# A change to a kernel

A Trainium2 kernel in raw Bass. Each change is traced through the code before it is run; then its result is given, and at the end why.

## The inputs

From the reference program:

~~~python
kernel_name = 'mk_perceiver_d1_seqx_r2_d00bf1'
~~~

The reference program's inputs, by name, type and shape:

~~~text
x: float32 [1, 512, 512]
ctx_1024: float32 [1, 8192, 512]
L0_xattn_Wq: float32 [512, 512]
L0_xattn_bq: float32 [512]
L0_xattn_Wk: float32 [512, 512]
L0_xattn_bk: float32 [512]
L0_xattn_Wv: float32 [512, 512]
L0_xattn_bv: float32 [512]
L0_xattn_Wo: float32 [512, 512]
L0_xattn_bo: float32 [512]
L0_attn_W_Q: float32 [512, 512]
L0_attn_W_K: float32 [512, 512]
L0_attn_W_V: float32 [512, 512]
L0_attn_W_O: float32 [512, 512]
L0_attn_q_ln_w: float32 [32]
L0_attn_q_ln_b: float32 [32]
L0_attn_k_ln_w: float32 [32]
L0_attn_k_ln_b: float32 [32]
L0_attn_sparse_W_V: float32 [16, 32, 128]
L0_attn_sparse_W_O: float32 [16, 128, 32]
L0_ffn_Wg: float32 [512, 8]
L0_ffn_W1: float32 [8, 512, 1024]
L0_ffn_b1: float32 [8, 1024]
L0_ffn_W2: float32 [8, 1024, 512]
L0_ffn_b2: float32 [8, 512]
~~~

## The kernel

This version passes the check below. Parts that the changes do not touch are left out, as marked.

~~~python
from contextlib import ExitStack
import concourse.bass as bass
from concourse import mybir
F32 = mybir.dt.float32
F32R = mybir.dt.float32r
BF16 = mybir.dt.bfloat16
U32 = mybir.dt.uint32
ALU = mybir.AluOpType
ACT = mybir.ActivationFunctionType
AX = mybir.AxisListType
P = 128
D = 512
DC = D // P
N = 512
NT = N // P
M = 8192
CH = 512
NCH = M // CH
KT = CH // P
H = 16
HD = D // H
HG = P // HD
G = H // HG
SCALE = HD ** -0.5
EPS = 1e-5
KEEP = 128
TOPM = 128
E = 8
FF = 1024
# ... lines 30 to 35 stand in the diff
ITEMS = ([("k", 0), ("k", 1)]
         + [item for m in range(BLOCKS - 1)
            for item in (("k", 2 * m + 2), ("k", 2 * m + 3), ("v", 2 * m), ("v", 2 * m + 1))]
# ... lines 39 to 42 left out
def f32(ap):
    return ap.bitcast(F32)
def allocators(nc, stack, tag):
    def sb(name, shape, dt=F32):
        return stack.enter_context(nc.sbuf_tensor(f"{tag}_{name}", shape, dt))
    def pb(name, shape, dt=F32):
        return stack.enter_context(nc.psum_tensor(f"{tag}_{name}", shape, dt))
    def sem(name):
        return stack.enter_context(nc.semaphore(f"{tag}_{name}"))
    return sb, pb, sem
def split_product(pe, out, a, b, last=True, first=True):
    n = len(a)
    for i in range(n):
        (ah, al), (bh, bl) = a[i], b[i]
        pe.matmul(out, ah, bh, start=(first and i == 0), stop=False)
        pe.matmul(out, ah, bl, start=False, stop=False)
        mm = pe.matmul(out, al, bh, start=False, stop=(last and i == n - 1))
    return mm
def split_chunk(pool, c, i):
# ... lines 62 to 64 left out
    if i >= RING:
        pool.wait_ge(c.s_out, 4 * (i - RING + 1))
    pool.tensor_copy(c.hi[b], raw[:, :, :]).then_inc(c.s_hi, 1)
# ... lines 68 to 75 stand in the diff
        std = sb("std", [P, NT])
        rstd = sb("rstd", [P, NT])
        h = sb("h", [P, NT, D])
        hT = sb("hT", [P, DC, N])
        tp = [pb(f"tp{i}", [P, N]) for i in range(2)]
        qp = [pb(f"qp{i}", [P, N]) for i in range(2)]
        x_in, wq_in, wk_in, wv_in, small_in = (sem(n) for n in ("x_in", "wq_in", "wk_in", "wv_in", "small_in"))
        s_const, s_ident = sem("const"), sem("ident")
        s_stats, s_var, s_std, s_rstd, s_h = sem("stats"), sem("var"), sem("std"), sem("rstd"), sem("h")
        s_tp, s_hT, s_q, s_qT, s_qhi, s_qlo, s_whi, s_wlo = (
            sem(n) for n in ("tp", "hT", "q", "qT", "qhi", "qlo", "whi", "wlo"))
        block = stack.enter_context(nc.Block())
        @block.sync
        def _(sp):
            def weights(name):
                return c.dram[name].rearrange("(k p) o -> p k o", p=P)
            sp.dma_start(c.x[:, :, :], c.dram["x"].rearrange("(t p) d -> p t d", p=P)).then_inc(x_in, 16)
            sp.dma_start(w_raw["wq"][:, :, :], weights("WqT")).then_inc(wq_in, 16)
            sp.dma_start(c.raw[0][:, :, :], c.dram["ctx"][0]).then_inc(c.ctx_in[0], 16)
            sp.dma_start(w_raw["wk"][:, :, :], weights("WkT")).then_inc(wk_in, 16)
            sp.dma_start(w_raw["wv"][:, :, :], weights("WvT")).then_inc(wv_in, 16)
            sp.wait_ge(c.s_lo, 1)
            sp.dma_start(c.raw[1][:, :, :], c.dram["ctx"][1]).then_inc(c.ctx_in[1], 16)
            sp.wait_ge(small_in, 64)
        @block.gpsimd
        def _(pool):
            pool.memset(c.ident[:, :], 0.0).then_inc(s_ident, 1)
            pool.wait_ge(s_ident, 1)
            pool.affine_select(out=c.ident[:, :], in_=c.ident[:, :], compare_op=ALU.not_equal, fill=1.0,
                               base=0, pattern=[[-1, P]], channel_multiplier=1).then_inc(s_ident, 1)
            pool.memset(c.ones[:, :], 1.0).then_inc(s_const, 1)
            pool.memset(c.one_row[:, :], 1.0).then_inc(s_const, 1)
            pool.wait_ge(s_const, 2)
            split_chunk(pool, c, 0)
            pool.wait_ge(s_whi, 2)
            pool.tensor_tensor(c.wv_lo[:, :, :], w_raw["wv"][:, :, :], f32(c.wv_hi[:, :, :]), ALU.subtract).then_inc(s_const, 1)
            split_chunk(pool, c, 1)
# ... lines 113 to 149 left out
        def _(pe):
            pe.wait_ge(s_ident, 2)
            pe.wait_ge(s_h, NT)
            for k in range(DC):
# ... lines 154 to 157 left out
                mm.then_inc(s_tp, 1)
            pe.wait_ge(wq_in, 16)
            pe.wait_ge(s_hT, DC)
            for g in range(G):
                if g >= 2:
                    pe.wait_ge(s_qT, g - 1)
                for k in range(DC):
                    mm = pe.matmul(qp[g % 2][:, :], w_raw["wq"][:, k, g * P:(g + 1) * P], hT[:, k, :],
# ... lines 166 to 169 left out
            for g in range(G):
                if g >= 2:
                    pe.wait_ge(c.k_lo_done, g - 1)
                split_product(pe, c.proj[g % 2][:, :],
                              [(c.wk_hi[:, k, g * P:(g + 1) * P], c.wk_lo[:, k, g * P:(g + 1) * P]) for k in range(DC)],
                              [(c.hi[0][:, k, :], c.lo[0][:, k, :]) for k in range(DC)]).then_inc(c.s_out, 1)
def layer_norm(dve, x, h, stats, mv, std, rstd, s_stats, s_var, s_std, s_rstd, s_h):
    for t in range(NT):
        dve.bn_stats(stats[:, t, :], x[:, t, :]).then_inc(s_stats, 1)
    for t in range(NT):
        dve.wait_ge(s_stats, t + 1)
        dve.bn_aggr(mv[:, t, :], stats[:, t, :]).then_inc(s_stats, 1)
    dve.wait_ge(s_stats, 2 * NT)
    dve.tensor_scalar(std[:, :], mv[:, :, 1], EPS, None, ALU.add).then_inc(s_var, 1)
# ... lines 184 to 186 left out
    for t in range(NT):
        dve.tensor_scalar(h[:, t, :], x[:, t, :], mv[:, t, 0:1], rstd[:, t:t + 1],
                          ALU.subtract, ALU.mult).then_inc(s_h, 1)
def project_context(nc, c):
    STEPS = BLOCKS * PER_BLOCK
    AHEAD = 4
# ... lines 193 to 196 left out
    def count(kind, o):
# ... lines 198 to 207 left out
    with ExitStack() as stack:
        sb, pb, sem = allocators(nc, stack, "ctx")
        hi, lo, k_hi, k_lo, proj = c.hi, c.lo, c.k_hi, c.k_lo, c.proj
# ... lines 211 to 214 left out
        best = sb("best", [P, H * NT, BLOCKS])
        dif = pb("dif", [P, 2 * CH])
        tot = [pb(f"tot{i}", [P, 2 * CH]) for i in range(2)]
        s_out, k_hi_done, k_lo_done = c.s_out, c.k_hi_done, c.k_lo_done
        v_done, s_pair, s_dif, s_size, s_tot, s_max, s_best, s_stack = (
            sem(n) for n in ("v_done", "pair", "dif", "size", "tot", "max", "best", "stack"))
# ... lines 221 to 226 stand in the diff
            return m, r // (2 * NT), r // 2 % NT, r % 2
        @block.sync
        def _(sp):
            def load(i):
                sp.wait_ge(c.s_lo, i - 1)
                sp.dma_start(c.raw[i % 2][:, :, :], c.dram["ctx"][ITEMS[i][1]]).then_inc(c.ctx_in[i % 2], 16)
            load(2)
            for o in range(4 * len(ITEMS)):
                kind, n = ITEMS[o // 4]
                at = o % 4
# ... lines 237 to 241 left out
                if kind == "k":
                    sp.wait_ge(k_hi_done, count("k", o + 1))
# ... lines 244 to 276 left out
        def _(pe):
            def project(o, part):
                kind, n = ITEMS[o // 4]
                b, at, out = o // 4 % RING, o % 4, proj[o % 2][:, :]
# ... lines 281 to 289 left out
                if kind == "k":
                    first = [(c.wk_hi[:, k, cols], c.wk_lo[:, k, cols]) for k in ks]
# ... lines 292 to 378 left out
        src, dst = part[HD * j:HD * j + HD, :, :], stacks[HD * place:HD * place + HD, j::HG, :]
# ... lines 380 to 386 left out
    s_set, s_turned = sem("set"), sem("turned")
    @block.vector
    def _(dve):
        flat = best[:, :, :].rearrange("p h t -> p (h t)")
        parts = shift[:, MROW:].rearrange("p (i two) -> p i two", two=2)
        dve.memset(shift[:, 0:MROW], 0.0).then_inc(s_set, 1)
        dve.tensor_scalar(shift_hi[:, :], flat, -1.0, None, ALU.mult).then_inc(s_set, 1)
        dve.wait_ge(s_set, 2)
        dve.tensor_copy(parts[:, :, 0], f32(shift_hi[:, :])).then_inc(s_set, 1)
        dve.scalar_tensor_tensor(out=parts[:, :, 1], in0=flat, scalar=-1.0, in1=f32(shift_hi[:, :]),
                                 op0=ALU.mult, op1=ALU.subtract).then_inc(s_set, 1)
        for h in range(0, H, 2):
            dve.wait_ge(s_turned, h + 1)
            dve.tensor_copy(c.stacks[MROW:MROW + 2, h, :], rows[h % 4][MROW:MROW + 2, :]).then_inc(s_row[0], 1)
    @block.scalar
    def _(act):
        for h in range(1, H, 2):
            act.wait_ge(s_turned, h + 1)
            act.activation(c.stacks[MROW:MROW + 2, h, :], rows[h % 4][MROW:MROW + 2, :], ACT.Copy).then_inc(s_row[1], 1)
    @block.tensor
    def _(pe):
        pe.wait_ge(s_set, 4)
        for h in range(H):
            if h >= 4:
                pe.wait_ge(s_row[h % 2], h // 2 - 1)
            for t in range(NT):
                i = h * NT + t
                mm = pe.transpose(rows[h % 4][0:MROW + 2, t * P:(t + 1) * P], shift[:, 2 * i:2 * i + MROW + 2], c.ident[:, :])
            mm.then_inc(s_turned, 1)
        for half in range(2):
            pe.wait_ge(s_row[half], H // 2)
def attend_context(nc, c):
    CHUNKS = 3
    BODY = CHUNKS * KT
    TILES = NCH * KT
    LOOPS = NCH // CHUNKS
    REST = TILES - LOOPS * BODY
    RING = UNIT = BODY // 2
# ... lines 425 to 429 left out
    with ExitStack() as stack:
        sb, pb, sem = allocators(nc, stack, "att")
# ... lines 432 to 441 left out
        s_ones, s_sc, s_exp, s_pv, s_add, s_sum, s_whole = (
            sem(n) for n in ("ones", "sc", "exp", "pv", "add", "sum", "whole"))
# ... lines 444 to 447 left out
        block = stack.enter_context(nc.Block())
        rows = [sc[i // 2][:, i % 2 * N:i % 2 * N + N] for i in range(4)]
        maximum_rows(nc, block, c, sem, c.neg, shift, shift_hi, rows, s_row)
        @block.gpsimd
        def _(pool):
            for b in range(CHUNKS):
                pool.memset(f32(kst[b][MROW:MROW + 2, :, :]), 1.0).then_inc(s_ones, 1)
# ... lines 455 to 561 left out
        def _(dve):
            def add(g, i, u):
# ... lines 564 to 576 left out
            def normalise(g):
# ... lines 578 to 581 left out
                dve.tensor_tensor(c.aoT[:, g, :], whole[:, :], rs[:, :], ALU.mult).then_inc(s_norm, 1)
                dve.wait_ge(s_norm, g + 1)
                dve.tensor_scalar(c.aoT[:, g, :], c.aoT[:, g, :], c.bv[:, g:g + 1], None, ALU.add).then_inc(s_out, 1)
            for g in range(G):
# ... lines 586 to 589 left out
                with dve.Fori(1, LOOPS) as i:
                    for u in range(BODY):
                        add(g, i, u)
                for u in range(TILES - REST, TILES):
                    add(g, 0, u)
                dve.wait_ge(s_pv, TILES * (g + 1))
                if g:
                    dve.wait_ge(s_norm, g)
# ... lines 598 to 611 stand in the diff
            sem(n) for n in ("mm", "x", "stats", "var", "std", "h", "tp", "hT"))
        block = stack.enter_context(nc.Block())
        @block.tensor
        def _(pe):
            pe.wait_ge(w_in, 16)
            for t in range(NT):
                if bias is not None:
                    pe.matmul(acc[t][:, :], c.one_row[:, :], bias, start=True, stop=False)
                for k in range(DC):
                    mm = pe.matmul(acc[t][:, :], srcT[:, k, t * P:(t + 1) * P], w[:, k, :],
# ... lines 622 to 627 left out
            mm.then_inc(s_tp, 1)
# ... lines 629 to 650 left out
        def _(act):
            for t in range(NT):
                act.wait_ge(s_var, t + 1)
                act.activation(std[:, t:t + 1], std[:, t:t + 1], ACT.Sqrt).then_inc(s_std, 1)
            act.wait_ge(s_tp, 1)
            for k in range(DC // 2, DC):
                act.activation(hT[:, k, :], tp[:, k, :], ACT.Copy).then_inc(s_hT, 1)
            act.wait_ge(s_hT, DC // 2)
# ... lines 659 to 664 left out
def self_projections(nc, c):
    with ExitStack() as stack:
        sb, pb, sem = allocators(nc, stack, "sp")
        total = sb("total", [P, NT * H])
        mean = sb("mean", [P, NT * H])
        spread = sb("spread", [P, NT * H])
# ... lines 671 to 675 left out
        hi = sb("hi", [P, G, N], F32R)
# ... lines 677 to 680 left out
        s_raw, s_cen, s_sq, s_var, s_std, s_nrm, s_tp, s_full, s_hi, s_lo, s_v, s_val, s_ones = (
            sem(n) for n in ("raw", "cen", "sq", "var", "std", "nrm", "tp", "full", "hi", "lo", "v", "val", "ones"))
        s_copy_act, s_copy_dve, s_copy_dma = sem("copy_act"), sem("copy_dve"), sem("copy_dma")
        s_step = sem("step")
        block = stack.enter_context(nc.Block())
# ... lines 686 to 688 left out
        def wide(ap):
            return ap[:, :].unsqueeze(2).broadcast_to([P, NT * H, HD])
        @block.sync
        def _(sp):
            for n, (stacks, second_hi, _, _) in enumerate(KINDS):
                sp.wait_ge(s_hi, G * (n + 1))
                stack_copies(sp, stacks, f32(hi[:, :, :]), second_hi, s_copy_dma)
            sp.wait_ge(s_copy_dma, 16 * 2 * HG)
# ... lines 697 to 729 left out
            def step(instruction):
                nonlocal steps
                steps += 1
                instruction.then_inc(s_step, 1)
                dve.wait_ge(s_step, steps)
# ... lines 735 to 807 left out
        def _(pool):
            pool.memset(f32(c.skst[MROW:MROW + 2, :, :]), 1.0).then_inc(s_ones, 1)
            pool.wait_ge(s_ones, 1)
def self_attend(nc, c):
    STEPS = HG * NT
    LEAD = STEPS + NT
    with ExitStack() as stack:
        sb, pb, sem = allocators(nc, stack, "sa")
# ... lines 816 to 820 left out
        rows = pb("rows", [P, N])
# ... lines 822 to 824 left out
        s_full, s_max, s_set, s_hi, s_parts, s_t, s_row, s_sc, s_exp, s_pv, s_rs, s_out = (
            sem(n) for n in ("full", "max", "set", "hi", "parts", "t", "row", "sc", "exp", "pv", "rs", "out"))
        block = stack.enter_context(nc.Block())
        @block.tensor
        def _(pe):
# ... lines 830 to 849 left out
            def weighted(T):
# ... lines 851 to 858 left out
                for j in range(HG):
                    at = slice(HD * j, HD * j + HD)
# ... lines 861 to 894 left out
        def _(dve):
            parts = shift[:, MROW:].rearrange("p (i two) -> p i two", two=2)
            dve.memset(shift[:, 0:MROW], 0.0).then_inc(s_set, 1)
            def normalise(g):
# ... lines 899 to 903 left out
                dve.tensor_tensor(c.aoT[:, g, :], o[:, :], rs[:, :], ALU.mult).then_inc(s_out, 1)
            for h in range(H):
                for i in range(NT * h, NT * h + NT):
                    dve.wait_ge(s_full, i + 1)
                    dve.tensor_reduce(c.neg[:, h, i % NT:i % NT + 1], full[i % 2][:, :], AX.X, ALU.max).then_inc(s_max, 1)
                at = slice(NT * h, NT * h + NT)
                best = c.neg[:, h, :]
                dve.wait_ge(s_max, NT * (h + 1))
                dve.tensor_scalar(shift_hi[:, at], best, -1.0, None, ALU.mult).then_inc(s_hi, 1)
                dve.wait_ge(s_hi, h + 1)
                dve.tensor_copy(parts[:, at, 0], f32(shift_hi[:, at])).then_inc(s_parts, 1)
                dve.scalar_tensor_tensor(out=parts[:, at, 1], in0=best, scalar=-1.0, in1=f32(shift_hi[:, at]),
                                         op0=ALU.mult, op1=ALU.subtract).then_inc(s_parts, 1)
                if h % HG == 2 and h // HG >= 2:
                    normalise(h // HG - 2)
            for g in (G - 2, G - 1):
                normalise(g)
            dve.wait_ge(s_out, G)
# ... lines 922 to 929 stand in the diff
        bo = sb("bo", [P, HG, HD])
        flat = sb("flat", [P, G, N])
        z = sb("z", [P, 2, N])
        left = sb("left", [P, 2, N])
        top = sb("top", [P, 2, 8])
        zs = sb("zs", [P, 2, N])
        zp = [pb(f"zp{i}", [P, N]) for i in range(2)]
        yp = [pb(f"yp{g}", [P, N]) for g in range(G)]
# ... lines 938 to 943 stand in the diff
            dst = flat[HD * i:HD * i + HD, :, :].rearrange("d b (t g j) -> d b t g j", g=G, j=HG)[:, :, :, :, j]
            src = c.aoT[HD * j:HD * j + HD, :, :].rearrange("d g (b i t) -> d b i t g", i=HG, t=rows_per_block)[:, :, i, :, :]
            return dst, src
        @block.sync
        def _(sp):
            for j in range(HG):
# ... lines 950 to 960 stand in the diff
                pool.tensor_copy(bo[rows, :, :], om[rows, :].unsqueeze(1).broadcast_to([64, HG, HD])).then_inc(s_bo, 1)
                pool.wait_ge(s_bo, 3 * half + 1)
                pool.affine_select(out=bo[rows, :, :], in_=bo[rows, :, :], compare_op=ALU.is_ge, fill=0.0, base=0,
                                   pattern=[[-H, HG], [0, HD]], channel_multiplier=1).then_inc(s_bo, 1)
                pool.wait_ge(s_bo, 3 * half + 2)
                pool.affine_select(out=bo[rows, :, :], in_=bo[rows, :, :], compare_op=ALU.is_ge, fill=0.0, base=H - 1,
                                   pattern=[[H, HG], [0, HD]], channel_multiplier=-1).then_inc(s_bo, 1)
            pool.wait_ge(s_bo, 6)
        @block.vector
        def _(dve):
            dve.wait_ge(w_in, 16 * 3 * HG)
            dve.tensor_reduce(vm[:, :], wv[:, :, :], AX.X, ALU.add).then_inc(s_vm, 1)
            dve.tensor_reduce(om[:, :], wo[:, :, :], AX.X, ALU.add).then_inc(s_om, 1)
            dve.wait_ge(s_om, 1)
            dve.tensor_scalar(om[:, :], om[:, :], 1.0 / TOPM, None, ALU.mult).then_inc(s_om, 1)
            dve.wait_ge(s_vm, 1)
            dve.wait_ge(s_zero, 1)
            for j in range(HG):
                rows = slice(HD * j, HD * j + HD)
# ... lines 980 to 1004 left out
        def _(pe):
# ... lines 1006 to 1013 left out
            for g in range(G):
                pe.wait_ge(s_zs, g // 2 + 1)
                rows = slice(64 * (g % 2), 64 * (g % 2) + 64)
                pe.matmul(yp[g][:, :], bo[rows, :, :].rearrange("p j d -> p (j d)"), zs[rows, g // 2, :],
                          start=True, stop=True).then_inc(s_y, 1)
        @block.scalar
        def _(act):
            for j in range(HG // 2):
# ... lines 1022 to 1028 stand in the diff
                act.wait_ge(s_y, g + 1)
                act.activation(c.yT[:, g, :], yp[g][:, :], ACT.Copy).then_inc(s_yT, 1)
            act.wait_ge(s_yT, G)
def route(nc, c):
    with ExitStack() as stack:
        sb, pb, sem = allocators(nc, stack, "rt")
# ... lines 1035 to 1040 stand in the diff
        ri = sb("ri", [P, NT])
        prob = sb("prob", [P, NT, E])
# ... lines 1043 to 1059 stand in the diff
            sp.dma_start(wg[:, :, :], c.dram["Wg"].rearrange("(k p) e -> p k e", p=P)).then_inc(w_in, 16)
            sp.dma_start(b2[:, :], c.dram["b2"]).then_inc(w_in, 16)
            sp.dma_start(c.b1[:, :, :], c.dram["b1"]).then_inc(w_in, 16)
            sp.wait_ge(w_in, 48)
# ... lines 1064 to 1070 stand in the diff
            for t in range(NT):
# ... lines 1072 to 1087 stand in the diff
            act.activation(scT[:, :], tp[0:E, :], ACT.Copy).then_inc(s_scT, 1)
        @block.vector
        def _(dve):
            steps = 0
            def step(instruction):
                nonlocal steps
                steps += 1
                instruction.then_inc(s_step, 1)
# ... lines 1096 to 1103 stand in the diff
            dve.wait_ge(s_exp, 1)
            step(dve.tensor_reduce(su[:, :], ex[:, :, :], AX.X, ALU.add))
            step(dve.reciprocal(ri[:, :], su[:, :]))
            step(dve.tensor_tensor(prob[:, :, :], ex[:, :, :], wide(ri[:, :]), ALU.mult))
            for t in range(NT):
# ... lines 1109 to 1229 stand in the diff
        c.ident = sb("ident", [P, P])
        c.ones = sb("ones", [P, HD])
        c.one_row = sb("one_row", [1, P])
        c.x = sb("x", [P, NT, D])
        c.hT = sb("hT", [P, DC, N])
        c.bq, c.bk, c.bv = sb("bq", [P, DC]), sb("bk", [P, DC]), sb("bv", [P, DC])
        c.bo = sb("bo", [1, D])
        c.neg = sb("neg", [P, H, NT])
        c.stacks = sb("stacks", [P, H, N], F32R)
        with ExitStack() as first:
            sb, pb, sem = allocators(nc, first, "f")
# ... lines 1241 to 1252 left out
                sem(n) for n in ("hi", "lo", "out", "k_hi_done", "k_lo_done"))
            prepare(nc, c)
            project_context(nc, c)
        with ExitStack() as own:
            sb, pb, sem = allocators(nc, own, "o")
            c.swoT = sb("swoT", [P, DC, D])
            c.aoT = sb("aoT", [P, G, N])
            c.yT = sb("yT", [P, G, N])
            c.wo_in, c.sq_in, c.sk_in, c.sv_in, c.so_in, c.aff_in = (
                sem(n) for n in ("wo_in", "sq_in", "sk_in", "sv_in", "so_in", "aff_in"))
            with ExitStack() as attention:
                sb, pb, sem = allocators(nc, attention, "a")
                c.swqT, c.swkT, c.swvT = (sb(n, [P, DC, D]) for n in ("swqT", "swkT", "swvT"))
                c.aff = sb("aff", [P, 4])
                c.woT = sb("woT", [P, DC, D])
                attend_context(nc, c)
                add_and_normalise(nc, c, "xo", c.aoT, c.woT, c.wo_in, c.hT, bias=c.bo[:, :])
                c.skst = sb("skst", [STK + 2, H, N], F32R)
                c.sval = sb("sval", [P, NT, D])
                self_projections(nc, c)
# ... lines 1273 to 1288 stand in the diff
    import numpy as _np
    import concourse.bacc as _bacc
    from concourse import mybir as _mybir
# ... lines 1292 to 1311 left out
    dram = {n: nc.dram_tensor(f"in_{n}", v.shape, _mybir.dt.from_np(v.dtype), kind="ExternalInput").ap()
            for n, v in arrays.items()}
    dram["out"] = nc.dram_tensor("out_0", (N, D), F32, kind="ExternalOutput").ap()
# ... lines 1315 to 1317 left out
~~~

## The check

Each version is built for the chip and then run in the instruction-level simulator with its race detector on. The run must end, and the outputs must be finite and agree with the reference within bounds. A version can fail by a data race, a semaphore race, a deadlock, NaN or inf, wrong values, a read of memory that it has not written, or a refusal by the build. The simulator fills memory that was never written with NaN and refuses most reads of bytes that still belong to an earlier tile.

## Change 1, to the kernel above

~~~diff
--- before.py
+++ after.py
@@ -30,6 +30,9 @@
 FC = FF // P
 NEG = -3.0e38
 STK = 3 * HD
+SPILL = 7
+AHEAD = 3
+XIN = 4
 RING = 3
 BLOCKS = NCH // 2
 PER_BLOCK = G * NT * 2
@@ -68,8 +71,12 @@
     pool.wait_ge(c.s_hi, i + 1)
     pool.tensor_tensor(c.lo[b], raw[:, :, :], f32(c.hi[b]), ALU.subtract).then_inc(c.s_lo, 1)
 def prepare(nc, c):
+    c.spent = []
     with ExitStack() as stack:
-        sb, pb, sem = allocators(nc, stack, "prep")
+        sb, pb, _ = allocators(nc, stack, "prep")
+        def sem(name):
+            c.spent.append(nc.alloc_semaphore(name=f"prep_{name}"))
+            return c.spent[-1]
         w_raw = {n: sb(f"{n}_raw", [P, DC, D]) for n in ("wq", "wk", "wv")}
         stats = sb("stats", [P, NT, 6])
         mv = sb("mv", [P, NT, 2])
@@ -221,6 +228,7 @@
         k_hi_out = [[sem(f"k_hi_out{b}{w}") for w in range(2)] for b in range(2)]
         k_lo_out = [sem(f"k_lo_out{w}") for w in range(2)]
         v_out = [sem(f"v_out{w}") for w in range(2)]
+        nc.clear_and_free_semaphores(c.spent)
         block = stack.enter_context(nc.Block())
         def place(i):
             m, r = divmod(i, PER_BLOCK)
@@ -598,14 +606,14 @@
                 dve.tensor_copy(whole[:, :], o[:, :]).then_inc(s_whole, 1)
             normalise(G - 1)
             dve.wait_ge(s_out, G)
-def add_and_normalise(nc, c, name, srcT, w, w_in, hT, bias=None):
+def add_and_normalise(nc, c, name, srcT, w, w_in, hT, bias=None, h=None):
     with ExitStack() as stack:
         sb, pb, sem = allocators(nc, stack, name)
         stats = sb("stats", [P, NT, 6])
         mv = sb("mv", [P, NT, 2])
         std = sb("std", [P, NT])
         rstd = sb("rstd", [P, NT])
-        h = sb("h", [P, NT, D])
+        h = sb("h", [P, NT, D]) if h is None else h
         acc = [pb(f"acc{t}", [P, D]) for t in range(NT)]
         tp = pb("tp", [P, DC, N])
         s_mm, s_x, s_stats, s_var, s_std, s_h, s_tp, s_hT = (
@@ -922,8 +930,9 @@
 def sparse_mix(nc, c):
     with ExitStack() as stack:
         sb, pb, sem = allocators(nc, stack, "mix")
-        wv = c.raw1[:, 0:H * TOPM // FF, :].rearrange("p k (h m) -> p (k h) m", m=TOPM)
-        wo = c.raw2[:, 0:HD * TOPM // D, :].rearrange("p k (d m) -> p (k d) m", m=TOPM)
+        wv = c.w1[AHEAD - 1][:, 0:H * TOPM // FF, :].rearrange("p k (h m) -> p (k h) m", m=TOPM)
+        wo = c.w2[AHEAD - 1][:, 0:HD * TOPM // D, :].rearrange("p k (d m) -> p (k d) m", m=TOPM)
+        blank = sb("blank", [P, D])
         vm = sb("vm", [P, H])
         om = sb("om", [P, HD])
         bv = sb("bv", [P, HG * H])
@@ -938,6 +947,7 @@
         w_in, s_zero, s_vm, s_om, s_bv, s_bo, s_zp, s_z, s_zs, s_y, s_yT = (
             sem(n) for n in ("w_in", "zero", "vm", "om", "bv", "bo", "zp", "z", "zs", "y", "yT"))
         s_top, s_left, s_flat_act, s_flat_dve = sem("top"), sem("left"), sem("flat_act"), sem("flat_dve")
+        s_blank, s_wiped = sem("blank"), sem("wiped")
         block = stack.enter_context(nc.Block())
         def regroup(j, i):
             rows_per_block = N // H
@@ -950,11 +960,20 @@
                 sp.dma_start(wv[HD * j:HD * j + HD, :, :], c.dram["spVT"]).then_inc(w_in, 16)
             for j in range(2 * HG):
                 sp.dma_start(wo[H * j:H * j + H, :, :], c.dram["spOT"]).then_inc(w_in, 16)
-            sp.wait_ge(s_vm, 1)
-            sp.wait_ge(s_om, 1)
+            for e in range(AHEAD):
+                if e == AHEAD - 1:
+                    sp.wait_ge(s_vm, 1)
+                    sp.wait_ge(s_om, 1)
+                sp.dma_start(c.w1[e][:, :, :], c.dram["W1"][e].rearrange("(k p) f -> p k f", p=P)).then_inc(c.in1[e], 16)
+                sp.dma_start(c.w2[e][:, :, :], c.dram["W2"][e].rearrange("(k p) d -> p k d", p=P)).then_inc(c.in2[e], 16)
+            sp.wait_ge(s_blank, 1)
+            sp.dma_start(c.rows_dram.rearrange("(n p) d -> p n d", p=P),
+                         blank[:, :].unsqueeze(1).broadcast_to([P, E + SPILL, D])).then_inc(s_wiped, 16)
+            sp.wait_ge(s_wiped, 16)
         @block.gpsimd
         def _(pool):
             pool.memset(bv[:, :], 0.0).then_inc(s_zero, 1)
+            pool.memset(blank[:, :], 0.0).then_inc(s_blank, 1)
             pool.wait_ge(s_om, 2)
             for half in range(2):
                 rows = slice(64 * half, 64 * half + 64)
@@ -1022,7 +1041,6 @@
                 for i in range(HG):
                     dst, src = regroup(j, i)
                     act.activation(dst, src, ACT.Copy).then_inc(s_flat_act, 1)
-        first_expert(nc, c, block)
         @block.scalar
         def _(act):
             for g in range(G):
@@ -1035,6 +1053,9 @@
         wg = sb("wg", [P, DC, E])
         b2 = sb("b2", [E, D])
         iota = sb("iota", [P, E])
+        turn = sb("turn", [P, SPILL])
+        earlier = sb("earlier", [P, P])
+        every = sb("every", [P, P])
         big = sb("big", [P, NT])
         ex = sb("ex", [P, NT, E])
         su = sb("su", [P, NT])
@@ -1043,17 +1064,29 @@
         top = sb("top", [P, NT, 8])
         idx = sb("idx", [P, NT, 8], U32)
         idf = sb("idf", [P, NT, 8])
-        m1 = sb("m1", [P, NT, E])
-        m2 = sb("m2", [P, NT, E])
+        pick = [sb(f"pick{k}", [P, NT, E]) for k in range(2)]
+        mask = sb("mask", [P, NT, E])
+        score = sb("score", [P, NT, E])
         two = sb("two", [P, NT])
         rt = sb("rt", [P, NT])
         scT = sb("scT", [E, N])
+        more = [sb(f"more{k}", [P, E]) for k in range(3)]
+        upto = [sb(f"upto{k}", [P, E]) for k in range(2)]
+        move = sb("move", [P, E])
+        late = sb("late", [P, NT, E])
+        place = sb("place", [P, NT, E])
+        mine = sb("mine", [P, NT, E])
+        slot = sb("slot", [P, 2, NT])
+        passed = sb("passed", [P, SPILL, E])
+        owner = sb("owner", [P, SPILL])
         lg = pb("lg", [P, NT, E])
+        rank = pb("rank", [P, NT, E])
+        count = pb("count", [P, E])
         tp = pb("tp", [P, N])
         ac = [pb(f"ac{t}", [P, D]) for t in range(NT)]
-        w_in, s_lg, s_step, s_exp, s_iota, s_score, s_tp, s_scT, s_ac, s_hi = (
-            sem(n) for n in ("w_in", "lg", "step", "exp", "iota", "score", "tp", "scT", "ac", "hi"))
-        s_sub = sem("sub")
+        w_in, s_lg, s_step, s_exp, s_set, s_mask, s_rank, s_score, s_tp, s_scT, s_ac = (
+            sem(n) for n in ("w_in", "lg", "step", "exp", "set", "mask", "rank", "score", "tp", "scT", "ac"))
+        s_sub, s_slot, s_owner, s_spread = sem("sub"), sem("slot"), sem("owner"), sem("spread")
         block = stack.enter_context(nc.Block())
         @block.sync
         def _(sp):
@@ -1064,7 +1097,20 @@
         @block.gpsimd
         def _(pool):
             pool.iota(iota[:, :], pattern=[[1, E]], base=0, channel_multiplier=0,
-                      allow_small_or_imprecise_dtypes=True).then_inc(s_iota, 1)
+                      allow_small_or_imprecise_dtypes=True).then_inc(s_set, 1)
+            pool.iota(turn[:, :], pattern=[[1, SPILL]], base=0, channel_multiplier=0,
+                      allow_small_or_imprecise_dtypes=True).then_inc(s_set, 1)
+            pool.memset(every[:, :], 1.0).then_inc(s_set, 1)
+            pool.wait_ge(s_set, 3)
+            pool.affine_select(out=earlier[:, :], in_=every[:, :], compare_op=ALU.is_gt, fill=0.0,
+                               base=0, pattern=[[1, P]], channel_multiplier=-1).then_inc(s_set, 1)
+            pool.wait_ge(s_set, 4)
+            for k in range(2):
+                pool.wait_ge(s_slot, k + 1)
+                for t in range(NT):
+                    pool.indirect_dma_start(out=c.rows_dram, out_offset=bass.IndirectOffsetOnAxis(ap=c.slot[:, NT * k + t:NT * k + t + 1], axis=0),
+                                            in_=c.h[:, t, :], in_offset=None).then_inc(s_spread, 16)
+            pool.wait_ge(s_spread, 16 * 2 * NT)
         @block.tensor
         def _(pe):
             pe.wait_ge(w_in, 48)
@@ -1072,16 +1118,24 @@
                 for k in range(DC):
                     mm = pe.matmul(lg[:, t, :], c.hT[:, k, t * P:(t + 1) * P], wg[:, k, :], start=(k == 0), stop=(k == DC - 1))
             mm.then_inc(s_lg, 1)
+            pe.wait_ge(s_set, 4)
+            pe.wait_ge(s_mask, 1)
+            for t in range(NT):
+                pe.matmul(count[:, :], every[:, :], mask[:, t, :], start=(t == 0), stop=(t == NT - 1)).then_inc(s_rank, 1)
+            for t in range(NT):
+                for u in range(t):
+                    pe.matmul(rank[:, t, :], every[:, :], mask[:, u, :], start=(u == 0), stop=False)
+                mm = pe.matmul(rank[:, t, :], earlier[:, :], mask[:, t, :], start=(t == 0), stop=True)
+            mm.then_inc(s_rank, 1)
             pe.wait_ge(s_score, 1)
             for t in range(NT):
-                mm = pe.transpose(tp[0:E, t * P:(t + 1) * P], c.score[:, t, :], c.ident[:, :])
+                mm = pe.transpose(tp[0:E, t * P:(t + 1) * P], score[:, t, :], c.ident[:, :])
             mm.then_inc(s_tp, 1)
             pe.wait_ge(s_scT, 1)
             for t in range(NT):
                 pe.matmul(ac[t][:, :], scT[:, t * P:(t + 1) * P], b2[:, :], start=True, stop=True).then_inc(s_ac, 1)
         @block.scalar
         def _(act):
-            act.activation(c.hT_hi[:, :, :], c.hT[:, :, :], ACT.Copy).then_inc(s_hi, 1)
             act.wait_ge(s_sub, 1)
             act.activation(ex[:, :, :], ex[:, :, :], ACT.Exp).then_inc(s_exp, 1)
             act.wait_ge(s_tp, 1)
@@ -1096,8 +1150,8 @@
                 dve.wait_ge(s_step, steps)
             def wide(ap, n=E):
                 return ap.unsqueeze(2).broadcast_to([P, NT, n])
-            dve.wait_ge(s_hi, 1)
-            step(dve.tensor_tensor(c.hT_lo[:, :, :], c.hT[:, :, :], f32(c.hT_hi[:, :, :]), ALU.subtract))
+            def tall(ap):
+                return ap.unsqueeze(1).broadcast_to([P, NT, E])
             dve.wait_ge(s_lg, 1)
             step(dve.tensor_reduce(big[:, :], lg[:, :, :], AX.X, ALU.max))
             dve.tensor_tensor(ex[:, :, :], lg[:, :, :], wide(big[:, :]), ALU.subtract).then_inc(s_sub, 1)
@@ -1109,121 +1163,218 @@
                 step(dve.max(out=top[:, t, :], in_=prob[:, t, :]))
                 step(dve.max_index(out=idx[:, t, :], in_max=top[:, t, :], in_values=prob[:, t, :]))
             step(dve.tensor_copy(idf[:, :, :], idx[:, :, :]))
-            dve.wait_ge(s_iota, 1)
-            number = iota[:, :].unsqueeze(1).broadcast_to([P, NT, E])
-            step(dve.tensor_tensor(m1[:, :, :], number, wide(idf[:, :, 0]), ALU.is_equal))
-            step(dve.tensor_tensor(m2[:, :, :], number, wide(idf[:, :, 1]), ALU.is_equal))
-            step(dve.tensor_tensor(m1[:, :, :], m1[:, :, :], m2[:, :, :], ALU.add))
+            dve.wait_ge(s_set, 4)
+            for k in range(2):
+                step(dve.tensor_tensor(pick[k][:, :, :], tall(iota[:, :]), wide(idf[:, :, k]), ALU.is_equal))
+            dve.tensor_tensor(mask[:, :, :], pick[0][:, :, :], pick[1][:, :, :], ALU.add).then_inc(s_mask, 1)
             step(dve.tensor_tensor(two[:, :], top[:, :, 0], top[:, :, 1], ALU.add))
             step(dve.reciprocal(rt[:, :], two[:, :]))
-            step(dve.tensor_tensor(m2[:, :, :], prob[:, :, :], m1[:, :, :], ALU.mult))
-            dve.tensor_tensor(c.score[:, :, :], m2[:, :, :], wide(rt[:, :]), ALU.mult).then_inc(s_score, 1)
+            for k in range(2):
+                step(dve.tensor_tensor(c.share[:, k, :], top[:, :, k], rt[:, :], ALU.mult))
+            dve.wait_ge(s_mask, 1)
+            step(dve.tensor_tensor(mine[:, :, :], prob[:, :, :], mask[:, :, :], ALU.mult))
+            dve.tensor_tensor(score[:, :, :], mine[:, :, :], wide(rt[:, :]), ALU.mult).then_inc(s_score, 1)
+            dve.wait_ge(s_rank, NT)
+            for k in range(3):
+                step(dve.tensor_scalar(more[k][:, :], count[:, :], 128.0 * (k + 1), None, ALU.is_gt))
+            step(dve.tensor_tensor(more[0][:, :], more[0][:, :], more[1][:, :], ALU.add))
+            step(dve.tensor_tensor(more[0][:, :], more[0][:, :], more[2][:, :], ALU.add))
+            src = more[0]
+            for n, by in enumerate((1, 2, 4)):
+                dst = upto[n % 2]
+                step(dve.tensor_copy(dst[:, 0:by], src[:, 0:by]))
+                step(dve.tensor_tensor(dst[:, by:E], src[:, by:E], src[:, 0:E - by], ALU.add))
+                src = dst
+            step(dve.tensor_tensor(move[:, :], src[:, :], more[0][:, :], ALU.subtract))
+            step(dve.tensor_tensor(move[:, :], move[:, :], iota[:, :], ALU.subtract))
+            step(dve.tensor_scalar(move[:, :], move[:, :], 128.0, 128.0 * (E - 1), ALU.mult, ALU.add))
+            dve.wait_ge(s_rank, NT + 1)
+            step(dve.tensor_scalar(late[:, :, :], rank[:, :, :], 128.0, None, ALU.is_ge))
+            step(dve.tensor_tensor(late[:, :, :], late[:, :, :], tall(move[:, :]), ALU.mult))
+            step(dve.tensor_tensor(place[:, :, :], rank[:, :, :], late[:, :, :], ALU.add))
+            step(dve.scalar_tensor_tensor(out=place[:, :, :], in0=tall(iota[:, :]), scalar=128.0, in1=place[:, :, :],
+                                          op0=ALU.mult, op1=ALU.add))
+            for k in range(2):
+                step(dve.tensor_tensor(mine[:, :, :], pick[k][:, :, :], place[:, :, :], ALU.mult))
+                step(dve.tensor_reduce(slot[:, k, :], mine[:, :, :], AX.X, ALU.add))
+                dve.tensor_copy(c.slot[:, NT * k:NT * k + NT], slot[:, k, :]).then_inc(s_slot, 1)
+            step(dve.tensor_tensor(passed[:, :, :], turn[:, :].unsqueeze(2).broadcast_to([P, SPILL, E]),
+                                   src[:, :].unsqueeze(1).broadcast_to([P, SPILL, E]), ALU.is_ge))
+            step(dve.tensor_reduce(owner[:, :], passed[:, :, :], AX.X, ALU.add))
+            dve.tensor_scalar(c.owner[:, :], owner[:, :], E - 1.0, None, ALU.min).then_inc(s_owner, 1)
             for t in range(NT):
                 dve.wait_ge(s_ac, t + 1)
                 step(dve.tensor_tensor(c.x[:, t, :], ac[t][:, :], c.x[:, t, :], ALU.add))
-def first_expert(nc, c, block):
-    @block.sync
-    def _(sp):
-        sp.dma_start(c.raw1[:, :, :], c.dram["W1"][0].rearrange("(k p) f -> p k f", p=P)).then_inc(c.in1, 16)
-        sp.dma_start(c.raw2[:, :, :], c.dram["W2"][0].rearrange("(k p) d -> p k d", p=P)).then_inc(c.in2, 16)
-    @block.scalar
-    def _(act):
-        act.wait_ge(c.in1, 16)
-        act.activation(c.w1_hi[:, :, :], c.raw1[:, :, :], ACT.Copy).then_inc(c.s_hi1, 1)
-        act.wait_ge(c.in2, 16)
-        act.activation(c.w2_hi[:, :, :], c.raw2[:, :, :], ACT.Copy).then_inc(c.s_hi2, 1)
-    @block.gpsimd
-    def _(pool):
-        pool.wait_ge(c.s_hi1, 1)
-        pool.tensor_tensor(c.w1_lo[:, :, :], c.raw1[:, :, :], f32(c.w1_hi[:, :, :]), ALU.subtract).then_inc(c.s_lo1, 1)
-        pool.wait_ge(c.s_hi2, 1)
-        pool.tensor_tensor(c.w2_lo[:, :, :], c.raw2[:, :, :], f32(c.w2_hi[:, :, :]), ALU.subtract).then_inc(c.s_lo2, 1)
+            dve.wait_ge(s_owner, 1)
+            dve.wait_ge(s_slot, 2)
 def experts(nc, c):
-    PRIME = 8
-    HALF = 4
+    TILES = E + SPILL
     with ExitStack() as stack:
         sb, pb, sem = allocators(nc, stack, "ex")
-        raw1, raw2, w1_hi, w1_lo, w2_hi, w2_lo = c.raw1, c.raw2, c.w1_hi, c.w1_lo, c.w2_hi, c.w2_lo
-        in1, in2, s_hi1, s_lo1, s_hi2, s_lo2 = c.in1, c.in2, c.s_hi1, c.s_lo1, c.s_hi2, c.s_lo2
-        hid = sb("hid", [P, 2, N])
-        hid_hi, hid_lo = c.stacks[:, 0:FC, :], c.stacks[:, FC:2 * FC, :]
-        hp = [pb(f"hp{i}", [P, N]) for i in range(HALF)]
-        yp = [pb(f"yp{t}", [P, D]) for t in range(NT)]
-        s_hp, s_hid, s_hh, s_hl, s_yp, s_acc = (sem(n) for n in ("hp", "hid", "hh", "hl", "yp", "acc"))
-        s_done = sem("done")
+        w1, w2 = c.w1, c.w2
+        room = f32(c.stacks[:, :, :])
+        xin = [room[:, b, :] for b in range(XIN)]
+        gy = room[:, XIN:XIN + 2 * NT, :]
+        xT = [sb(f"xT{b}", [P, DC, P]) for b in range(2)]
+        hs = [sb(f"hs{b}", [P, FF]) for b in range(2)]
+        hidT = [sb(f"hidT{b}", [P, FC, P]) for b in range(2)]
+        ysb = [sb(f"ysb{b}", [P, D]) for b in range(2)]
+        hp = [pb(f"hp{i}", [P, 512]) for i in range(2)]
+        yp = [pb(f"yp{i}", [P, D]) for i in range(2)]
+        tx = pb("tx", [P, DC, P])
+        th = [pb(f"th{i}", [P, FC // 2, P]) for i in range(2)]
+        x_in = [sem(f"x_in{b}") for b in range(XIN)]
+        y_out = [sem(f"y_out{b}") for b in range(2)]
+        s_tx, s_xT, s_hp, s_hs, s_th, s_hid, s_yp, s_y = (
+            sem(n) for n in ("tx", "xT", "hp", "hs", "th", "hid", "yp", "y"))
+        g_in = [sem(f"g_in{t}") for t in range(NT)]
+        s_x, s_done = sem("x"), sem("done")
         block = stack.enter_context(nc.Block())
         @block.sync
         def _(sp):
-            with sp.Fori(1, E) as e:
-                sp.wait_ge(s_lo1, e)
-                sp.dma_start(raw1[:, :, :], c.dram["W1"][e].rearrange("(k p) f -> p k f", p=P)).then_inc(in1, 16)
-                sp.wait_ge(s_lo2, e)
-                sp.dma_start(raw2[:, :, :], c.dram["W2"][e].rearrange("(k p) d -> p k d", p=P)).then_inc(in2, 16)
-            sp.wait_ge(s_acc, NT * E + PRIME)
-            sp.dma_start(c.dram["out"].rearrange("(t p) d -> p t d", p=P), c.x[:, :, :]).then_inc(s_done, 16)
-            sp.wait_ge(s_done, 16)
+            def rows(tau):
+                if tau >= XIN:
+                    sp.wait_ge(s_tx, tau - XIN + 1)
+                sp.dma_start(xin[tau % XIN], c.rows_dram[tau * P:tau * P + P, :]).then_inc(x_in[tau % XIN], 16)
+            def store(tau):
+                sp.wait_ge(s_y, tau + 1)
+                sp.dma_start(c.back_dram[tau * P:tau * P + P, :], ysb[tau % 2][:, :]).then_inc(y_out[tau % 2], 16)
+            for tau in range(XIN):
+                rows(tau)
+            for tau in range(AHEAD, TILES + 1):
+                if tau < TILES:
+                    b = tau % AHEAD
+                    if tau < E:
+                        first, second = c.dram["W1"][tau], c.dram["W2"][tau]
+                    else:
+                        e = sp.value_load(c.owner[0:1, tau - E:tau - E + 1], min_val=0, max_val=E - 1)
+                        first = c.dram["W1"][bass.ds(e, 1)].rearrange("one r f -> (one r) f")
+                        second = c.dram["W2"][bass.ds(e, 1)].rearrange("one r f -> (one r) f")
+                    sp.wait_ge(s_hp, 2 * (tau - AHEAD + 1))
+                    sp.dma_start(w1[b][:, :, :], first.rearrange("(k p) f -> p k f", p=P)).then_inc(c.in1[b], 16)
+                    if tau >= XIN:
+                        rows(tau)
+                    sp.wait_ge(s_yp, tau - AHEAD + 1)
+                    sp.dma_start(w2[b][:, :, :], second.rearrange("(k p) d -> p k d", p=P)).then_inc(c.in2[b], 16)
+                    store(tau - AHEAD)
+            for tau in range(TILES - AHEAD, TILES):
+                store(tau)
+            for b in range(2):
+                sp.wait_ge(y_out[b], 16 * ((TILES + 1 - b) // 2))
+            for t in range(NT):
+                sp.wait_ge(s_x, 2 * t + 2)
+                sp.dma_start(c.dram["out"][t * P:t * P + P, :], c.x[:, t, :]).then_inc(s_done, 16)
+            sp.wait_ge(s_done, 16 * NT)
         @block.gpsimd
         def _(pool):
-            with pool.Fori(1, E) as e:
-                pool.wait_ge(s_hi1, e + 1)
-                pool.tensor_tensor(w1_lo[:, :, :], raw1[:, :, :], f32(w1_hi[:, :, :]), ALU.subtract).then_inc(s_lo1, 1)
-                pool.wait_ge(s_hi2, e + 1)
-                pool.tensor_tensor(w2_lo[:, :, :], raw2[:, :, :], f32(w2_hi[:, :, :]), ALU.subtract).then_inc(s_lo2, 1)
+            for b in range(2):
+                pool.wait_ge(y_out[b], 16 * ((TILES + 1 - b) // 2))
+            for t in range(NT):
+                for k in range(2):
+                    pool.indirect_dma_start(out=gy[:, 2 * t + k, :], out_offset=None, in_=c.back_dram,
+                                            in_offset=bass.IndirectOffsetOnAxis(ap=c.slot[:, NT * k + t:NT * k + t + 1], axis=0)
+                                            ).then_inc(g_in[t], 16)
+            for t in range(NT):
+                pool.wait_ge(g_in[t], 32)
         @block.tensor
         def _(pe):
-            pe.sem_inc(s_hp, PRIME)
-            pe.sem_inc(s_yp, PRIME)
-            with pe.Fori(0, E) as e:
-                pe.wait_ge(s_lo1, e + 1)
+            def turn_rows(tau):
+                pe.wait_ge(x_in[tau % XIN], 16 * (tau // XIN + 1))
+                if tau:
+                    pe.wait_ge(s_xT, tau)
+                for k in range(DC):
+                    mm = pe.transpose(tx[:, k, :], xin[tau % XIN][:, k * P:(k + 1) * P], c.ident[:, :])
+                mm.then_inc(s_tx, 1)
+            def hidden(tau):
+                b = tau % AHEAD
+                pe.wait_ge(c.in1[b], 16 * (tau // AHEAD + 1))
+                pe.wait_ge(s_xT, tau + 1)
+                for half in range(2):
+                    if tau:
+                        pe.wait_ge(s_hs, 2 * (tau - 1) + half + 1)
+                    for k in range(DC):
+                        mm = pe.matmul(hp[half][:, :], xT[tau % 2][:, k, :], w1[b][:, k, 512 * half:512 * half + 512],
+                                       start=(k == 0), stop=(k == DC - 1))
+                    mm.then_inc(s_hp, 1)
+            def turn_hidden(tau):
+                for half in range(2):
+                    pe.wait_ge(s_hs, 2 * tau + half + 1)
+                    if tau:
+                        pe.wait_ge(s_hid, FC * (tau - 1) + FC // 2 * (half + 1))
+                    for f in range(FC // 2):
+                        at = (FC // 2 * half + f) * P
+                        mm = pe.transpose(th[half][:, f, :], hs[tau % 2][:, at:at + P], c.ident[:, :])
+                    mm.then_inc(s_th, 1)
+            def outward(tau):
+                b = tau % AHEAD
+                pe.wait_ge(c.in2[b], 16 * (tau // AHEAD + 1))
+                pe.wait_ge(s_hid, FC * (tau + 1))
+                if tau >= 2:
+                    pe.wait_ge(s_y, tau - 1)
                 for f in range(FC):
-                    pe.wait_ge(s_hid, FC * e + f - HALF + 1 + PRIME)
-                    split_product(pe, hp[f % HALF][:, :],
-                                  [(w1_hi[:, k, f * P:(f + 1) * P], w1_lo[:, k, f * P:(f + 1) * P]) for k in range(DC)],
-                                  [(c.hT_hi[:, k, :], c.hT_lo[:, k, :]) for k in range(DC)]).then_inc(s_hp, 1)
-                pe.wait_ge(s_lo2, e + 1)
-                pe.wait_ge(s_hl, FC * e + FC + PRIME)
-                for t in range(NT):
-                    pe.wait_ge(s_acc, NT * (e - 1) + t + 1 + PRIME)
-                    split_product(pe, yp[t][:, :],
-                                  [(hid_hi[:, f, t * P:(t + 1) * P], hid_lo[:, f, t * P:(t + 1) * P]) for f in range(FC)],
-                                  [(w2_hi[:, f, :], w2_lo[:, f, :]) for f in range(FC)]).then_inc(s_yp, 1)
+                    mm = pe.matmul(yp[tau % 2][:, :], hidT[tau % 2][:, f, :], w2[b][:, f, :], start=(f == 0), stop=(f == FC - 1))
+                mm.then_inc(s_yp, 1)
+            turn_rows(0)
+            for tau in range(TILES):
+                hidden(tau)
+                if tau + 1 < TILES:
+                    turn_rows(tau + 1)
+                if tau:
+                    outward(tau - 1)
+                turn_hidden(tau)
+            outward(TILES - 1)
         @block.scalar
         def _(act):
-            act.sem_inc(s_hid, PRIME)
-            def hidden(e, b1):
+            for tau in range(TILES):
+                for half in range(2):
+                    act.wait_ge(s_hp, 2 * tau + half + 1)
+                    if tau >= 2:
+                        act.wait_ge(s_th, 2 * (tau - 2) + half + 1)
+                    act.activation(hs[tau % 2][:, 512 * half:512 * half + 512], hp[half][:, :], ACT.Copy).then_inc(s_hs, 1)
+                if tau < E:
+                    b1 = c.b1[:, :, tau:tau + 1]
+                else:
+                    e = act.value_load(c.owner[0:1, tau - E:tau - E + 1], min_val=0, max_val=E - 1)
+                    b1 = c.b1[:, :, bass.ds(e, 1)]
+                if tau >= 2:
+                    act.wait_ge(s_yp, tau - 1)
                 for f in range(FC):
-                    act.wait_ge(s_hp, FC * e + f + 1 + PRIME)
-                    act.wait_ge(s_hl, FC * e + f - 2 + 1 + PRIME)
-                    act.activation(hid[:, f % 2, :], hp[f % HALF][:, :], ACT.Relu, bias=b1[:, f, :]).then_inc(s_hid, 1)
-            hidden(0, c.b1[:, :, 0:1])
-            with act.Fori(1, E) as e:
-                act.wait_ge(in1, 16 * e + 16)
-                act.wait_ge(s_hp, FC * e + PRIME)
-                act.activation(w1_hi[:, :, :], raw1[:, :, :], ACT.Copy).then_inc(s_hi1, 1)
-                act.wait_ge(in2, 16 * e + 16)
-                act.wait_ge(s_yp, NT * e + PRIME)
-                act.activation(w2_hi[:, :, :], raw2[:, :, :], ACT.Copy).then_inc(s_hi2, 1)
-                hidden(e, c.b1[:, :, bass.ds(e, 1)])
+                    half, at = divmod(f, FC // 2)
+                    if at == 0:
+                        act.wait_ge(s_th, 2 * tau + half + 1)
+                    act.activation(hidT[tau % 2][:, f, :], th[half][:, at, :], ACT.Relu, bias=b1[:, f, :]).then_inc(s_hid, 1)
         @block.vector
         def _(dve):
-            dve.sem_inc(s_hl, PRIME)
-            dve.sem_inc(s_acc, PRIME)
-            with dve.Fori(0, E) as e:
-                dve.wait_ge(s_yp, NT * e + PRIME)
-                for f in range(FC):
-                    dve.wait_ge(s_hid, FC * e + f + 1 + PRIME)
-                    dve.tensor_copy(hid_hi[:, f, :], hid[:, f % 2, :]).then_inc(s_hh, 1)
-                    dve.wait_ge(s_hh, FC * e + f + 1)
-                    dve.tensor_tensor(hid_lo[:, f, :], hid[:, f % 2, :], f32(hid_hi[:, f, :]), ALU.subtract).then_inc(s_hl, 1)
-                for t in range(NT):
-                    dve.wait_ge(s_yp, NT * e + t + 1 + PRIME)
-                    dve.wait_ge(s_acc, NT * (e - 1) + t + 1 + PRIME)
-                    dve.scalar_tensor_tensor(out=c.x[:, t, :], in0=yp[t][:, :], scalar=c.score[:, t, bass.ds(e, 1)],
-                                             in1=c.x[:, t, :], op0=ALU.mult, op1=ALU.add).then_inc(s_acc, 1)
+            def take_rows(tau):
+                dve.wait_ge(s_tx, tau + 1)
+                if tau >= 2:
+                    dve.wait_ge(s_hp, 2 * (tau - 1))
+                dve.tensor_copy(xT[tau % 2][:, :, :], tx[:, :, :]).then_inc(s_xT, 1)
+            def take_out(tau):
+                dve.wait_ge(s_yp, tau + 1)
+                if tau >= 2:
+                    dve.wait_ge(y_out[tau % 2], 16 * (tau // 2))
+                dve.tensor_copy(ysb[tau % 2][:, :], yp[tau % 2][:, :]).then_inc(s_y, 1)
+            take_rows(0)
+            for tau in range(TILES):
+                if tau + 1 < TILES:
+                    take_rows(tau + 1)
+                if tau:
+                    take_out(tau - 1)
+            take_out(TILES - 1)
+            for t in range(NT):
+                dve.wait_ge(g_in[t], 32)
+                for k in range(2):
+                    if k:
+                        dve.wait_ge(s_x, 2 * t + 1)
+                    dve.scalar_tensor_tensor(out=c.x[:, t, :], in0=gy[:, 2 * t + k, :], scalar=c.share[:, k, t:t + 1],
+                                             in1=c.x[:, t, :], op0=ALU.mult, op1=ALU.add).then_inc(s_x, 1)
 def perceiver_layer(nc, dram):
     c = Ctx()
     c.dram = dram
     c.k_dram = nc.dram_tensor("keys_scratch", [NCH, G, 2, P, CH], F32).ap()
+    c.rows_dram = nc.dram_tensor("rows_scratch", [(E + SPILL) * P, D], F32).ap()
+    c.back_dram = nc.dram_tensor("back_scratch", [(E + SPILL) * P, D], F32).ap()
     c.v_dram = nc.dram_tensor("values_scratch", [NCH, G, P, KT, P], F32).ap()
     with ExitStack() as whole:
         sb, pb, sem = allocators(nc, whole, "g")
@@ -1273,16 +1424,17 @@
                 self_attend(nc, c)
             with ExitStack() as ffn:
                 sb, pb, sem = allocators(nc, ffn, "m")
-                c.raw1, c.raw2 = sb("raw1", [P, DC, FF]), sb("raw2", [P, FC, D])
-                c.w1_hi, c.w1_lo = sb("w1_hi", [P, DC, FF], F32R), sb("w1_lo", [P, DC, FF], F32R)
-                c.w2_hi, c.w2_lo = sb("w2_hi", [P, FC, D], F32R), sb("w2_lo", [P, FC, D], F32R)
-                c.in1, c.in2, c.s_hi1, c.s_lo1, c.s_hi2, c.s_lo2 = (
-                    sem(n) for n in ("in1", "in2", "hi1", "lo1", "hi2", "lo2"))
+                c.w1 = [sb(f"w1_{b}", [P, DC, FF]) for b in range(AHEAD)]
+                c.w2 = [sb(f"w2_{b}", [P, FC, D]) for b in range(AHEAD)]
+                c.in1 = [sem(f"in1_{b}") for b in range(AHEAD)]
+                c.in2 = [sem(f"in2_{b}") for b in range(AHEAD)]
                 sparse_mix(nc, c)
-                add_and_normalise(nc, c, "so", c.yT, c.swoT, c.so_in, c.hT)
-                c.hT_hi, c.hT_lo = sb("hT_hi", [P, DC, N], F32R), sb("hT_lo", [P, DC, N], F32R)
-                c.score = sb("score", [P, NT, E])
+                c.h = sb("h", [P, NT, D])
+                add_and_normalise(nc, c, "so", c.yT, c.swoT, c.so_in, c.hT, h=c.h)
                 c.b1 = sb("b1", [P, FC, E])
+                c.slot = sb("slot", [P, 2 * NT], U32)
+                c.owner = sb("owner", [P, SPILL], U32)
+                c.share = sb("share", [P, 2, NT])
                 route(nc, c)
                 experts(nc, c)
 def kernel(**inputs):
~~~

### Trace

1. Hunks in order.
- Constants SPILL=7, AHEAD=3, XIN=4.
- `prepare` takes its semaphores from `nc.alloc_semaphore` into `c.spent`. `project_context` calls `nc.clear_and_free_semaphores(c.spent)` before its block.
- `add_and_normalise` takes an optional `h`.
- `sparse_mix`: `wv`, `wo` become views of `c.w1[2]`, `c.w2[2]`. SP preloads three experts and zeroes `rows_dram` from `blank`. `first_expert` goes.
- `route`: ranks, slots, owners and shares, PSUM `rank` and `count`, and a scatter of `c.h`.
- `experts`: rewritten over 15 token tiles with a gather at the end.
- `perceiver_layer`: DRAM `rows_scratch`, `back_scratch`; SBUF `w1`, `w2`, `h`, `slot`, `owner`, `share`; hi/lo tensors go.

2. Semaphore clear. Can a cleared semaphore still be in use, or already be another's? The semaphores of `project_context` are allocated above the call, while the spent ones are still held, so none shares a number with them. `prepare`'s block has ended by then, and reuse comes only after the projection block. SP's last printed wait there, `sp.wait_ge(small_in, 64)`, covers the small loads. The waits for `wk_in` and `wv_in` are left out. No overlap is visible; how the helper emits its clear is not printed.

3. Space, the tightest phase that the change touches being `experts`. Group g: 512+128+512+8192+8192+48+2048+256+32768 = 52656. Own: 3×8192, giving 77232. `w1` and `w2`: 6×16384, giving 175536. `h` 8192, `b1` 256, `slot` 32, `owner` 28, `share` 32: 184076. Then `xT` 4096, `hs` 8192, `hidT` 8192, `ysb` 4096: 208652. The Trainium skill's SBUF page gives 224−16 = 208 KiB, 212992 bytes. About 4340 remain, above small-tensor padding. Could the limit be 192 KiB (196608)? The old mix phase held 175536+21504 = 197040, so no. It fits.

4. PSUM. `experts`: hp 2, yp 2, tx 1, th 2 = 7 banks. `route`: lg, rank, count, tp and four ac = 8 if each takes a bank. Would lg, rank and count pack into one? DVE reads `count` after `s_rank` 4 while PE still writes `rank`, which in a shared bank would collide. In the old `route`, a 128-byte `lg` preceded 2 KiB outputs, each of which must lie in one bank, so the allocator at least keeps those from straddling. One bank per tensor is the reading that fits, with exactly eight. Some risk remains here.

5. `sparse_mix`. Can expert 2's load overwrite `wv` or `wo` before they are reduced? At e=2 SP waits `s_vm` 1 and `s_om` 1, and the reductions that read both views carry those increments. Closed. Experts 0 and 1 use other tensors. `blank` is set by Pool (`s_blank`), the wipe covers 15×128 rows, and `sp.wait_ge(s_wiped, 16)` ends it before `route`.

6. Ranks. `earlier` keeps 1 where j−p>0, so lhsT.T @ mask counts tokens p<j. For t=2 the sum is every×mask0 (start), every×mask1, earlier×mask2 (stop). Groups run one after another, so a later start clears bits but no finished data. `s_rank` reaches 4 after `count` and 5 after `rank`, matching waits `NT` and `NT + 1`. `s_set` reaches 4 after `earlier`, and PE and DVE wait for 4.

7. Slots. Are seven spill tiles enough? There are 1024 picks; the extra tiles of k used experts total at most (1024+127k)/128 − k, below 8, so 7. An expert has at most 512 picks, so three thresholds suffice. The prefix goes more0→upto0 (1)→upto1 (2)→upto0 (4), never in place. For rank 128 of expert e: 128e+128+128(excl−e)+896 = 1024+128·excl, the first row of its spill tile. `owner` counts the experts whose inclusive prefix is ≤ s, which is right, and is capped at 7 for empty tiles. The largest row is below 1920.

8. DVE reuse of `mine`: the `score` operation reads it and a later step writes it, with no DVE wait on `s_score`. Does that race? The skill calls VectorE's queue strict FIFO, but its warnings concern reads after writes. Many steps stand between, each waiting for a later DVE instruction's completion, so the read is long over. A detector that credits each instruction only with its own semaphore could object; the increments come from one in-order engine.

9. Scatter. Pool waits `s_slot` k+1 and sends four DMAs per k, eight on `s_spread`, with one wait for 128. Only the full total is used, so partial counts cannot mislead. The rows of all picks differ, so no two DMAs write the same row. `c.h` was written in the preceding phase. A detector treating an indirect destination as the whole tensor would object; nothing printed settles it.

10. `experts`, weights. `in1[b]` for tau=0: 16; tau=3: reload after `s_hp` 2, wait 32; tau=14, b=2: wait 80, reload after `s_hp` 24. `w2` follows `s_yp` tau−2. Each slot has one load in flight.

11. Rows and PE. `xin[0]` is reloaded for tau=4 after `s_tx` 1. `xT[0]` for tau=2 waits `s_hp` 2, both halves of hidden(0). `tx` waits `s_xT`. `hp[half]` waits `s_hs`. `hs[0]` for tau=2 waits `s_th` 1, 2. `th[half]` waits `s_hid` 8(tau−1)+4(half+1). `hidT[0]` for tau=2 waits `s_yp` 1. `yp[0]` for tau=2 waits `s_y` 1. `ysb[0]` for tau=2 waits `y_out[0]` 16. All match.

12. Deadlock? PE trip 1: hidden(1), turn_rows(2), outward(0), turn_hidden(1). outward(0) needs `s_hid` 8, given by ACT's tile 0 after turn_hidden(0) in trip 0. PE trip 3 asks for rows(4), which SP issues in its tau=4 pass after tau=3's store(0). That needs `s_y` 1 from outward(0) in trip 1 and DVE's take_out(0) in trip 1. take_out(2) in DVE trip 3 needs store(0), already issued. Middle trip 7: rows(8) follows SP's store(4), whose outward(4) ran in trip 5. Last: SP's loop stores 0..11 and the tail 12..14. `y_out` totals are 8 and 7 stores, as waited. No cycle.

13. Operands and values. `value_load` reads `c.owner`, written in `route` with DVE waiting `s_owner`. `bass.ds(e, 1)` on `c.b1` was used before. Relu's bias sits on the FF partition of `hidT`, matching W2's "(k p) d". `b2` is added through `score`; `share` is the same normalised weight. Plain fp32 replaces the split products. Empty rows are zeros, so padding stays finite.

14. Gather. Pool waits both `y_out` totals, two DMAs per `g_in[t]` with the wait at 32, and rooms 4..11 do not meet `xin` 0..3. `s_x` orders the two adds, and `out` rows leave after 2t+2.

15. Weighing: no certain fault was found. The riskiest new access is the scatter into `rows_dram`, closed by distinct slots and `pool.wait_ge(s_spread, 16 * 2 * NT)`. The remaining doubts are a conservative race detector (steps 8 and 9), PSUM packing (step 4) and the semaphore clear (step 2). A pass is forecast.

Verdict before the run: it passes the check (chance of passing: 75 in 100).

### Result

The version passed the check. It also gave the right result on a Trainium2 chip.

## Why change 1 passed

A near version failed with a semaphore race:

~~~text
SemaphoreRace: SP (I-285) increments semaphore 115:ctx_k_hi_out00 from 0 to 16 but is not ordered after Pool (I-278), which cleared it: on hardware the increment may land before that and be discarded.
~~~

From that version to this one:

~~~diff
--- before.py
+++ after.py
@@ -72,10 +72,10 @@
     pool.tensor_tensor(c.lo[b], raw[:, :, :], f32(c.hi[b]), ALU.subtract).then_inc(c.s_lo, 1)
 def prepare(nc, c):
-    used = []
+    c.spent = []
     with ExitStack() as stack:
         sb, pb, _ = allocators(nc, stack, "prep")
         def sem(name):
-            used.append(nc.alloc_semaphore(name=f"prep_{name}"))
-            return used[-1]
+            c.spent.append(nc.alloc_semaphore(name=f"prep_{name}"))
+            return c.spent[-1]
         w_raw = {n: sb(f"{n}_raw", [P, DC, D]) for n in ("wq", "wk", "wv")}
         stats = sb("stats", [P, NT, 6])
@@ -181,5 +181,4 @@
                               [(c.wk_hi[:, k, g * P:(g + 1) * P], c.wk_lo[:, k, g * P:(g + 1) * P]) for k in range(DC)],
                               [(c.hi[0][:, k, :], c.lo[0][:, k, :]) for k in range(DC)]).then_inc(c.s_out, 1)
-    nc.clear_and_free_semaphores(used)
 def layer_norm(dve, x, h, stats, mv, std, rstd, s_stats, s_var, s_std, s_rstd, s_h):
     for t in range(NT):
@@ -230,4 +229,5 @@
         k_lo_out = [sem(f"k_lo_out{w}") for w in range(2)]
         v_out = [sem(f"v_out{w}") for w in range(2)]
+        nc.clear_and_free_semaphores(c.spent)
         block = stack.enter_context(nc.Block())
         def place(i):
~~~

The easiest place to break was recycling the semaphore numbers of `prepare`. The near version ran `nc.clear_and_free_semaphores(used)` at the end of `prepare`, before `project_context` allocated its own. A freed number could then be handed straight to `k_hi_out = [[sem(f"k_hi_out{b}{w}") ...`. The message shows it: number 115 is `ctx_k_hi_out00`, Pool (I-278) cleared it, and SP (I-285) incremented it with nothing ordering the increment after the clear. Number 115 having been a `prep_` semaphore is likely; the message does not print that name.

Change 1 keeps the list in `c.spent` and places `nc.clear_and_free_semaphores(c.spent)` after `v_out = [sem(f"v_out{w}") for w in range(2)]`. The `ctx_` semaphores printed there are then allocated while the spent ones are still held, so no number is shared. The Pool clear touches only numbers the projection block does not use, and they are first handed out again in later phases, after that block. How the block's end orders those phases is not printed; the pass shows it sufficed.

The rule comes from the message: an increment not ordered after the clear of its semaphore may be discarded on hardware.

The trace in hindsight. Step 2 decided it: the new semaphores are allocated "while the spent ones are still held", which is exactly what separates this version from the near one. It rested partly on left-out waits in `prepare` and on a helper whose clear is not printed.

The recount agrees: 208652 bytes in `experts`, `in1` waits of 16, 32 and 80, `y_out` totals of 8 and 7, and spill row 1024+128·excl.

The pass settles the doubts about the clear (step 2), the PSUM packing (step 4, a guess about the allocator), the detector and `mine` (step 8) and the indirect destination (step 9). The separate chip run gave the right result too.

To carry over. When a change clears and frees semaphores between phases, check whether the next phase's semaphores are allocated before or after the free. If after, a reused number needs its first increment ordered after the clear.
